# A change to a kernel

A Trainium2 kernel in raw Bass. Each change is traced through the code before it is run; then its result is given, and at the end why.

## The inputs

From the reference program:

~~~python
kernel_name = 'mk_prb_d1_jaxref_r4_1e84d6'
_drawn_inputs = setup_inputs
def setup_inputs(seed: int=0):
    np.random.seed(seed)
    _w = jnp.asarray
    def _L0_attn_setup():
        import jax, jax.numpy as jnp
        import numpy as np
        N_HEADS = 16
        HEAD_DIM = 64
        ROPE_THETA = 10000.0
        EPS = 1e-06
        def _rmsnorm(x, w):
            rms = jnp.sqrt(jnp.mean(jnp.square(x), axis=-1, keepdims=True) + EPS)
            return x / rms * w
        def _rope(x, cos, sin):
            x1, x2 = jnp.split(x, 2, axis=-1)
            return jnp.concatenate([x1 * cos - x2 * sin, x1 * sin + x2 * cos], axis=-1)
        key = jax.random.key(seed)
        ks = jax.random.split(key, 3)
        B, T, C = (2, 512, 256)
        x = jax.random.normal(ks[0], (B, T, C), dtype=jnp.float32)
        wqkv = jax.random.normal(ks[1], (3 * N_HEADS * HEAD_DIM, C), dtype=jnp.float32) * C ** (-0.5)
        wo = jax.random.normal(ks[2], (C, N_HEADS * HEAD_DIM), dtype=jnp.float32) * (N_HEADS * HEAD_DIM) ** (-0.5)
        q_norm_w = jnp.ones((HEAD_DIM,), dtype=jnp.float32)
        k_norm_w = jnp.ones((HEAD_DIM,), dtype=jnp.float32)
        return {'x': x, 'wqkv': wqkv, 'wo': wo, 'q_norm_w': q_norm_w, 'k_norm_w': k_norm_w}
    _L0_attn_in = _L0_attn_setup()
    def _L0_ffn_setup():
        import jax, jax.numpy as jnp
        import numpy as np
        B, S, H, E = (2, 2048, 256, 8)
        SCALE = 0.5
        key = jax.random.key(seed)
        k1, k2 = jax.random.split(key)
        x = jax.random.normal(k1, (B, S, H), dtype=jnp.float32)
        gate_w = jax.random.normal(k2, (E, H), dtype=jnp.float32) * 0.02
        coeff = SCALE * (1.0 + 0.05 * jnp.arange(E, dtype=jnp.float32))
        expert_w = coeff[:, None, None] * jnp.eye(H, dtype=jnp.float32)
        return {'x': x, 'gate_w': gate_w, 'expert_w': expert_w}
    _L0_ffn_in = _L0_ffn_setup()
    _d = {'L0_attn_x': _L0_attn_in['x'], 'L0_attn_wqkv': _L0_attn_in['wqkv'], 'L0_attn_wo': _L0_attn_in['wo'], 'L0_attn_q_norm_w': _L0_attn_in['q_norm_w'], 'L0_attn_k_norm_w': _L0_attn_in['k_norm_w'], 'L0_ffn_gate_w': _L0_ffn_in['gate_w'], 'L0_ffn_expert_w': _L0_ffn_in['expert_w']}
    _x0 = _d['L0_attn_x']
    _d['L0_attn_x'] = jax.random.normal(jax.random.fold_in(jax.random.key(seed), 1), (16, 512, 256), dtype=_x0.dtype)
    del _x0
    return _d
def setup_inputs(seed=0):
    import zlib
    import numpy as np
    out = dict(_drawn_inputs(seed))
    spreads = {'L0_attn_q_norm_w': (1.0, 0.6), 'L0_attn_k_norm_w': (1.0, 0.6)}
    factors = {}
    for name, (base, spread) in spreads.items():
        noise = np.random.default_rng([zlib.crc32(name.encode()), seed]).standard_normal(out[name].shape)
        drawn = base * np.exp(spread * noise) if base else spread * noise
        out[name] = jnp.asarray(drawn.astype(out[name].dtype))
    for name, factor in factors.items():
        out[name] = (out[name] * factor).astype(out[name].dtype)
    return out
~~~

## The kernel

This version passes the check below. Parts that the changes do not touch are left out, as marked.

~~~python
from contextlib import ExitStack
from functools import lru_cache
import numpy as np
import concourse.bass as bass
from concourse import mybir
from concourse.alu_op_type import AluOpType as ALU
ACT = mybir.ActivationFunctionType
AX = mybir.AxisListType
F32 = mybir.dt.float32
F32R = mybir.dt.float32r
BF16 = mybir.dt.bfloat16
U32 = mybir.dt.uint32
I32 = mybir.dt.int32
P = 128
HEADS = 16
D = 64
HEADS_OF_PAIR = 2
PAIRS = HEADS // HEADS_OF_PAIR
SCALE = D ** -0.5
RMS_EPS = 1e-6
LN_EPS = 1e-5
MASKED = -1e30
TERMS = ((0, 0), (0, 1), (1, 0))
ITEMS = (1, 3, 2, 0)
BANKS = 4
GROUP = 2
DEPTH = 3
LAST = (1, 1, 1, 2, 2, 2, 3, 3, 3, 4, 4, 4, 5, 5, 5)
STATS_PAIR = 4
NORM_PAIR = 5
XT_PAIR = 6
START_PAIR = 1
CHOOSE_PAIR = 7
class Seen:
    def __init__(self, eng):
        self.eng, self.n = eng, {}
    def __call__(self, sem, by=1):
        self.n[sem] = self.n.get(sem, 0) + by
        return self.n[sem]
def block_program(nc, x, wqkv_t, wo_t, norm_w, rope_cos, rope_sin, expert_t, out):
    B, T, C = x.shape
    NT = T // P
    NC = C // P
    E = expert_t.shape[2]
    PW = 2 * D
    U = B * PAIRS
    G = B // GROUP
    GT = GROUP * NT
    NS = GT + E - 1
    assert PW == P and E == PAIRS and C == 2 * P and T == 512 and B % GROUP == 0 and GROUP == 2
    x_rows = x.rearrange("b (t p) c -> b p t c", p=P)
    out_rows = out.rearrange("b (t p) c -> b p t c", p=P)
    with ExitStack() as ctx:
        def sb(name, shape, dt=F32):
            return ctx.enter_context(nc.sbuf_tensor(name, shape, dt))
        def sem(name):
            return ctx.enter_context(nc.semaphore(name))
        w_qkv = sb("w_qkv", [P, 2, NC, E + PAIRS * 3 * PW], F32R)
        w_out = sb("w_out", [P, 2, PAIRS, C], F32R)
        t_cos = sb("t_cos", [P, NT, 2, D])
        t_sin = sb("t_sin", [P, NT, 2, D])
        nw = sb("nw", [P, 2, D])
        ident = sb("ident", [P, P])
        ident_b = sb("ident_b", [P, P], BF16)
        mask_b = sb("mask_b", [P, P], BF16)
        counts_i = sb("counts_i", [P, NS], I32)
        tile_no = sb("tile_no", [P, NS])
        thresholds = sb("thresholds", [P, GT])
        tri_b = sb("tri_b", [P, P], BF16)
        ones_b = sb("ones_b", [P, P], BF16)
        before = sb("before", [P, E, E])
        neg_half = sb("neg_half", [P, 2, 4])
        xin = sb("xin", [P, NT, C])
        xn = sb("xn", [P, GROUP, NT, C])
        acc = sb("acc", [P, 4, NT, C])
        xn_t = sb("xn_t", [P, 2, NC, T], F32R)
        ln_stat = sb("ln_stat", [P, NT, 6])
        ln_mv = sb("ln_mv", [P, NT, 2])
        ln_ve = sb("ln_ve", [P, NT])
        ln_rstd = sb("ln_rstd", [P, NT])
        top = sb("top", [P, NT, 8])
        top_i = sb("top_i", [P, NT, 8], U32)
        chosen = sb("chosen", [P, NT])
        onehot = sb("onehot", [P, GT, E])
        onehot_b = sb("onehot_b", [P, (GT + 1) * E], BF16)
        rank = sb("rank", [P, GT + 1, E])
        filled = sb("filled", [P, E, GT])
        tiles_of_e = sb("tiles_of_e", [P, E])
        earlier = sb("earlier", [P, E, E])
        first_tile = sb("first_tile", [P, E])
        end_tile = sb("end_tile", [P, E])
        passed = sb("passed", [P, NS, E])
        tile_expert = sb("tile_expert", [P, NS])
        tile_expert_i = sb("tile_expert_i", [P, 2, NS], I32)
        slot_of_e = sb("slot_of_e", [P, GT, E])
        slot = sb("slot", [P, GT])
        slot_i = sb("slot_i", [P, 2, GT], U32)
        w_tile = sb("w_tile", [P, DEPTH, 2, NC, C], F32R)
        x_rows_s = sb("x_rows_s", [P, DEPTH, C])
        x_cols_s = sb("x_cols_s", [P, DEPTH, 2, NC, P], F32R)
        y_rows_s = sb("y_rows_s", [P, 2, C])
        y_back = sb("y_back", [P, NT, C])
        scores_g = sb("scores_g", [P, NT, E])
# ... lines 104 to 118 left out
        w_dram = nc.dram_tensor("w_dram", [E, P, 2, NC, C], F32).ap()
        x_dram = [nc.dram_tensor(f"x_dram{n}", [NS * P, C], F32).ap() for n in range(2)]
        y_dram = [nc.dram_tensor(f"y_dram{n}", [NS * P, C], F32).ap() for n in range(2)]
        ps_s = [ctx.enter_context(nc.psum_tensor(f"ps_s{i}", [P, 2, 512], F32)) for i in range(2)]
        ps_g = [ctx.enter_context(nc.psum_tensor(f"ps_g{i}", [P, 512], F32)) for i in range(BANKS)]
# ... lines 124 to 127 left out
        s_iota_dve = sem("s_iota_dve")
        s_pool_self = sem("s_pool_self")
        s_dve_self = sem("s_dve_self")
        s_masks_pe = sem("s_masks_pe")
# ... lines 132 to 150 left out
        s_qk_lo = sem("s_qk_lo")
# ... lines 152 to 192 left out
        def live(u):
            return 0 <= u < U
        def pair_of(u):
            return u % PAIRS
        def batch_of(u):
            return u // PAIRS
        def gate_cols(u):
            return E if pair_of(u) == 0 else 0
        def tile(t):
            return slice(t * P, (t + 1) * P)
        def width(k):
            return (ITEMS[k] + 1) * P
        def turns_x(u):
            return pair_of(u) == XT_PAIR and 0 <= batch_of(u) and batch_of(u) + 1 < B
        def ranks_in(u):
            return batch_of(u) // GROUP if live(u) and u % (GROUP * PAIRS) == PAIRS - 1 else None
        def slots_in(u):
            return ranks_in(u - 1)
        @lru_cache(None)
        def sorted_tiles(u):
            found = []
            for g in range(G):
                for s in range(NS):
                    if u == (U - 6 + LAST[s] if g == G - 1 else min(U - 6, g * GROUP * PAIRS + 13 + s)):
                        found.append(g * NS + s)
            return tuple(found)
        def back_in(u):
            for b in range(B):
                g, half = divmod(b, GROUP)
                if u == (U + half if g == G - 1 else g * GROUP * PAIRS + 28 + 3 * half):
                    return b
            return None
        def added_in(u):
            for b in range(B):
                g, half = divmod(b, GROUP)
                if u == (U + 1 + half if g == G - 1 else min(U, g * GROUP * PAIRS + 30 + 3 * half)):
                    return b
            return None
        def projection(u):
            if not 3 <= u < U + 3:
                return None
            return divmod(u - 3, 2)
        def prob_at(k):
            return sum(width(n) for n in range(k))
        def narrow(k):
            return ITEMS[k] <= 1
        def pt_parts(k):
            return ((0, 2),) if narrow(k) else ((0, 1), (1, 2))
        def pt_count(u, k, part):
            return sum(len(pt_parts(n)) for n in range(NT)) * u + sum(len(pt_parts(n)) for n in range(k)) + part + 1
        @lru_cache(None)
        def uses(u):
            found = []
            tiles = sorted_tiles(u)
            if live(u - 1):
                found += ["pt2.0", "pt2.1", "pt3.0"]
            found += [f"xs{i}" for i in tiles[0:2]]
            if live(u + 1):
                found += ["qkv3"]
            if live(u - 1):
                found += ["o"]
            found += [f"ex{i}" for i in tiles[0:1]] + [f"xs{i}" for i in tiles[2:3]]
            found += [f"ex{i}" for i in tiles[1:3]]
            if turns_x(u):
                found += ["xt0", "xt1"]
            if projection(u):
                found += ["proj"]
            if live(u + 1):
                found += ["kt", "qt"]
            if live(u + 2):
                found += ["qkv0"]
            if live(u):
                found += ["pt0.0"]
            if live(u + 2):
                found += ["qkv1", "qkv2"]
            if ranks_in(u) is not None:
                found += ["rank"]
            if live(u):
                found += ["pt1.0", "pt1.1"]
            return tuple(found)
        @lru_cache(None)
        def uses_until(u):
            return NC if u < -1 else uses_until(u - 1) + len(uses(u - 1))
        def g_bank(u, use):
            return (uses_until(u) + uses(u).index(use)) % BANKS
        def qkv_bank(u, t):
            return g_bank(u - 1 if t >= 3 else u - 2, f"qkv{t}")
        def qk_bank(u, n):
            return g_bank(u - 1, ("kt", "qt")[n])
        def xt_bank(b, c):
            return g_bank((b - 1) * PAIRS + XT_PAIR, f"xt{c}") if b else c
        def row_parts(b):
            return (slice(0, 2), slice(2, NT)) if b == B - 1 else (slice(0, NT),)
        def scatters(u):
            for n in range(3):
                g = slots_in(u - 1 - n)
                if g is not None and g < G - 1:
                    return g, range(3 * n, min(3 * n + 3, GT))
            for n in range(2):
                g = slots_in(u - n)
                if g == G - 1:
                    return g, range(NT * n, NT * n + NT)
            return None
        def gathers(u):
            found = []
            for n in range(2):
                b = back_in(u - n)
                if b is not None and b < B - GROUP:
                    found.append((b, range(2 * n, 2 * n + 2)))
                elif b is not None and n == 0:
                    found.append((b, range(NT)))
            return found
        def gathered(b):
            return xn[:, b % GROUP, :, :] if b >= B - GROUP else y_back[:, :, :]
        def back_sem(b):
            return (s_y_last[b % GROUP], 16 * NT) if b >= B - GROUP else (s_y_back[b % 2], NT * loads(b))
        def loads(i, of=2):
            return 16 * (i // of + 1)
        staged = (prob_t[:, :, :, :].rearrange("p a t n -> p (a t n)"), prob[:, :, :].rearrange("p h n -> p (h n)"),
                  acc[:, 0:2, :, :].rearrange("p a t c -> p (a t c)"))
        def weight_chunks():
            stop = (0, E + 3 * PW, E + PAIRS * 3 * PW // 2, E + PAIRS * 3 * PW)
            places = ((0, 0), (0, stop[1]), (0, 2 * stop[1]), (0, stop[1] + stop[2]), (1, 0), (2, 0))
            for n, (to, at) in enumerate(places):
                c, first, last = n % NC, stop[n // NC], stop[n // NC + 1]
                yield w_qkv[:, :, c, first:last], wqkv_t[:, c, first:last], staged[to][:, at:at + last - first]
        wo_raw = acc[:, 2:4, :, :].rearrange("p a t (n c) -> p (a t n) c", c=C)
        we_raw = y_back[:, :, :].rearrange("p (n k) c -> p n k c", n=2)
        @block.sync
        def _(sp):
# ... lines 323 to 349 left out
                    .then_inc(s_w_tile[i % DEPTH], 16)
            def store(i):
                g, s = divmod(i, NS)
                sp.wait_ge(s_ys, i + 1)
                sp.dma_start(y_dram[g % 2][s * P:(s + 1) * P, :], y_rows_s[:, i % 2, :]).then_inc(s_y_stored[i % 2], 16)
            def unit(u):
                if 0 <= u < E:
                    sp.wait_ge(s_we_split, u + 1)
                    sp.dma_start(w_dram[u], w_tile[:, u % 2, :, :, :].bitcast(F32)).then_inc(s_we_stored[u % 2], 16)
                    if u + 2 < E:
                        sp.dma_start(we_raw[:, u % 2, :, :], expert_t[:, :, u + 2, :]).then_inc(s_we_loaded[u % 2], 16)
                b = batch_of(u)
                if live(u) and pair_of(u) == START_PAIR and b + 1 < B:
                    sp.wait_ge(s_x_free, b + 1)
                    sp.dma_start(xin[:, :, :], x_rows[b + 1]).then_inc(s_x_loaded, 16)
                if u == E + 2:
                    for i in range(DEPTH):
                        fetch(i)
                for i in sorted_tiles(u):
                    store(i)
                    if i + DEPTH < G * NS:
                        fetch(i + DEPTH)
                b = added_in(u)
                if b is not None:
                    for n, rows in enumerate(row_parts(b)):
                        sp.wait_ge(s_y_added, b + 1 + n)
                        sp.dma_start(out_rows[b][:, rows, :], acc[:, b % 4, rows, :]).then_inc(s_out_stored[b % 2], 16)
            for u in units:
                unit(u)
            for n in range(2):
                sp.wait_ge(s_out_stored[n], 16 * (B // 2 + n))
        @block.gpsimd
        def _(pool):
            seen = Seen(pool)
            pool.memset(ident[:, :], 0.0)
            pool.memset(ident_b[:, :], 0.0)
            pool.memset(mask_b[:, :], 0.0)
            pool.memset(tri_b[:, :], 0.0)
            pool.memset(ones_b[:, :], 1.0)
            pool.memset(before[:, :, :], 0.0)
            pool.memset(onehot_b[:, GT * E:], 0.0)
            pool.memset(xn[:, 1, 0, :], 0.0).then_inc(s_x_zero, 1)
            pool.memset(neg_half[:, :, :], -0.5)
            pool.memset(qk_sq[:, :, :, D:D + 1], D * RMS_EPS)
            pool.iota(counts_i[:, :], [[1, NS]], base=0, channel_multiplier=0).then_inc(s_pool_self, 1)
            pool.wait_ge(s_pool_self, seen(s_pool_self))
            for m in (ident, ident_b):
                pool.affine_select(out=m[:, :], in_=m[:, :], compare_op=ALU.not_equal, fill=1.0,
                                   base=0, pattern=[[-1, P]], channel_multiplier=1)
            pool.affine_select(out=mask_b[:, :], in_=mask_b[:, :], compare_op=ALU.is_ge, fill=MASKED,
                               base=0, pattern=[[-1, P]], channel_multiplier=1)
            pool.affine_select(out=tri_b[:, :], in_=tri_b[:, :], compare_op=ALU.is_ge, fill=1.0,
                               base=0, pattern=[[-1, P]], channel_multiplier=1).then_inc(s_masks_pe, 1)
            pool.affine_select(out=before[:, :, :], in_=before[:, :, :], compare_op=ALU.is_ge, fill=1.0,
                               base=0, pattern=[[-1, E], [1, E]], channel_multiplier=0)
            pool.tensor_copy(tile_no[:, :], counts_i[:, :]).then_inc(s_iota_dve, 1)
            def row_deviations(b):
                pool.wait_ge(s_var_pool, b + 1)
                pool.tensor_tensor(ln_rstd[:, :], ln_ve[:, :], neg_half[:, 0, :], ALU.pow).then_inc(s_rstd_dve, 1)
            def rotate(u, t):
                cos, sin, rot = [y.rearrange("p (h two d) -> p h two d", two=2, d=D // 2)
                                 for y in (qk_cos[:, t % 2, :], qk_sin[:, t % 2, :], qk_rot[:, t, :])]
                pool.wait_ge(s_products, NT * u + t + 1)
                for a in range(2):
                    r = pool.tensor_tensor(rot[:, :, a, :], cos[:, :, a, :], sin[:, :, 1 - a, :], ALU.add)
                r.then_inc(s_rot, 1)
            def scale(u, ts):
                pool.wait_ge(s_sums, NT * u + ts[-1] + 1)
                pool.tensor_tensor(rms_inv[:, ts[0]:ts[-1] + 1, :], ss[:, ts[0]:ts[-1] + 1, :], neg_half[:, :, :],
                                   ALU.pow).then_inc(s_pool_self, 1)
                pool.wait_ge(s_pool_self, seen(s_pool_self))
                for t in ts:
                    rot = qk_rot[:, t, :].rearrange("p (n d) -> p n d", d=D)
                    r = pool.tensor_tensor(rot, rot, rms_inv[:, t, :].unsqueeze(2).to_broadcast([P, 4, D]), ALU.mult)
                return r
            def scatter_rows(g, ts):
                pool.wait_ge(s_slots, g + 1)
                if g == 0 and ts.start == 0:
                    pool.wait_ge(s_zeroed, 32)
                for t in ts:
                    pool.indirect_dma_start(x_dram[g % 2], bass.IndirectOffsetOnAxis(ap=slot_i[:, g % 2, t:t + 1], axis=0),
                                            xn[:, t // NT, t % NT, :], None).then_inc(s_scattered, 16)
            def gather_rows(b, ts):
                g, half = divmod(b, GROUP)
                for n in range(2):
                    pool.wait_ge(s_y_stored[n], 16 * ((NS * (g + 1) + 1 - n) // 2))
                if 1 <= b < B - GROUP:
                    pool.wait_ge(s_y_added, b)
                for t in ts:
                    at = slot_i[:, g % 2, half * NT + t:half * NT + t + 1]
                    pool.indirect_dma_start(gathered(b)[:, t, :], None, y_dram[g % 2],
                                            bass.IndirectOffsetOnAxis(ap=at, axis=0)).then_inc(back_sem(b)[0], 16)
            def unit(u):
                if live(u + 1):
# ... lines 444 to 460 left out
            for table in (t_cos, t_sin):
                r = pool.tensor_copy(table[:, :, 1, :], table[:, :, 0, :])
            r.then_inc(s_pool_self, 1)
            pool.wait_ge(s_pool_self, seen(s_pool_self))
            for table in (t_cos, t_sin):
                for t in range(NT):
# ... lines 467 to 471 left out
        def _(act):
            def take_xt(b):
                for c in range(NC):
                    act.wait_ge(s_xt, NC * b + c + 1)
                    act.activation(xn_t[:, 0, c, :], ps_g[xt_bank(b, c)][:, :], ACT.Copy).then_inc(s_xt_hi, 1)
            def take_qkv(u, t):
                gate = gate_cols(u)
                ps = ps_g[qkv_bank(u, t)][:, gate:]
                n = NT * u + t
                act.wait_ge(s_qkv, n + 1)
                if n >= 2:
                    act.wait_ge(s_sums, n - 1)
                act.activation(qk_sq[:, t % 2, :, 0:D], ps[:, 0:2 * PW].rearrange("p (n d) -> p n d", d=D), ACT.Square)
                if gate:
                    act.activation(scores_g[:, t, :], ps_g[qkv_bank(u, t)][:, 0:E], ACT.Copy).then_inc(s_gate, 1)
                act.activation(v[:, u % 3, t, :], ps[:, 2 * PW:3 * PW], ACT.Copy).then_inc(s_v, 1)
            def take_qk(u):
                for n, dst in enumerate((k_t, q_t)):
                    act.wait_ge(s_qk_t, 2 * u + n + 1)
                    act.activation(dst[:, 0, :], ps_g[qk_bank(u, n)][:, :], ACT.Copy).then_inc(s_qk_hi, 1)
            def softmax(u, k):
                i, w, n = ITEMS[k], width(k), NT * u + k
                act.wait_ge(s_max, n + 1)
                if n == 0:
                    act.wait_ge(s_w_free, 6)
                for h in range(HEADS_OF_PAIR):
                    r = act.activation(prob[:, h, prob_at(k):prob_at(k) + w], ps_s[n % 2][:, h, 0:w], ACT.Exp, bias=neg_max[:, i, h:h + 1],
                                       scale=1.0, accum_out=row_sum[:, u % 2, k, h:h + 1])
                    r.then_inc(s_prob, 1)
            def take_pt(u, k):
                i, w = ITEMS[k], width(k)
                if u == 0 and k == 0:
                    act.wait_ge(s_w_free, 4)
                for part, (h0, h1) in enumerate(pt_parts(k)):
                    act.wait_ge(s_pt, pt_count(u, k, part))
                    act.activation(prob_t[:, h0:h1, 0:i + 1, tile(i)],
                                   ps_g[g_bank(u + k // 2, f"pt{k}.{part}")][:, 0:(h1 - h0) * w].rearrange("p (h j q) -> p h j q",
                                                                                                 h=h1 - h0, q=P),
                                   ACT.Copy).then_inc(s_prob_t, 1)
            def scale_probs(u, k):
                n, w = NT * u + k, width(k)
                act.wait_ge(s_inv, 2 * u + k // 2 + 1)
                for h in range(HEADS_OF_PAIR):
                    r = act.activation(prob[:, h, prob_at(k):prob_at(k) + w], prob[:, h, prob_at(k):prob_at(k) + w], ACT.Copy, scale=sum_inv[:, k, h:h + 1])
                r.then_inc(s_narrow, 1)
            def split_weights(n):
                act.wait_ge(s_wo_loaded, 16)
                act.activation(w_out[:, 0, n, :], wo_raw[:, n, :], ACT.Copy)
                act.wait_ge(s_we_loaded[n % 2], loads(n))
                if n >= 2:
                    act.wait_ge(s_we_stored[n % 2], loads(n - 2))
                act.activation(w_tile[:, n % 2, 0, :, :], we_raw[:, n % 2, :, :], ACT.Copy).then_inc(s_split_hi, 1)
            def take_o(u):
                act.wait_ge(s_o, u + 1)
                act.activation(o_t[:, 0, u % 4, :], ps_g[g_bank(u + 1, "o")][:, :], ACT.Copy).then_inc(s_o_hi, 1)
            def take_xs(u, i):
                act.wait_ge(s_xs_t, i + 1)
                act.activation(x_cols_s[:, i % DEPTH, 0, :, :].rearrange("p c t -> p (c t)"), ps_g[g_bank(u, f"xs{i}")][:, 0:C],
                               ACT.Copy).then_inc(s_xs_hi, 1)
            def take_ys(u, i):
                act.wait_ge(s_expert, i + 1)
                if i >= 2:
                    act.wait_ge(s_y_stored[i % 2], loads(i - 2))
                act.activation(y_rows_s[:, i % 2, :], ps_g[g_bank(u, f"ex{i}")][:, 0:C], ACT.Copy).then_inc(s_ys, 1)
            def unit(u):
                tiles = sorted_tiles(u)
                if live(u - 1):
                    take_pt(u - 1, 2)
                    take_pt(u - 1, 3)
                for i in tiles[0:2]:
                    take_xs(u, i)
                if live(u + 1):
                    take_qkv(u + 1, 3)
                if live(u):
                    softmax(u, 0)
                    softmax(u, 1)
                if live(u - 1):
                    take_o(u - 1)
                if u == -1:
                    for n in range(2, 6):
                        high_weights(n)
                for i in tiles[0:1]:
                    take_ys(u, i)
                for i in tiles[2:3]:
                    take_xs(u, i)
                if live(u):
                    scale_probs(u, 0)
                if turns_x(u):
                    take_xt(batch_of(u) + 1)
                for i in tiles[1:3]:
                    take_ys(u, i)
                if 0 <= u < E:
                    split_weights(u)
                if live(u + 1):
                    take_qk(u + 1)
                if live(u):
                    softmax(u, 2)
                if live(u + 2):
                    take_qkv(u + 2, 0)
                if live(u):
                    take_pt(u, 0)
                if live(u + 2):
                    take_qkv(u + 2, 1)
                if live(u):
                    softmax(u, 3)
                if live(u + 2):
                    take_qkv(u + 2, 2)
                if live(u):
                    scale_probs(u, 3)
                    take_pt(u, 1)
            def high_weights(n):
                dst, src, raw = tuple(weight_chunks())[n]
                act.wait_ge(w_loaded[n], 16)
                act.activation(dst[:, 0, :], raw, ACT.Copy).then_inc(s_w_hi, 1)
            high_weights(0)
            high_weights(1)
            take_xt(0)
            for u in units:
                unit(u)
        @block.tensor
        def _(pe):
            until = [() for _ in range(BANKS)]
            def bank(i, *released):
                for sem, n in until[i]:
                    pe.wait_ge(sem, n)
                until[i] = released
                return ps_g[i]
            def product(ps, lhs, rhs, parts):
                for c in parts:
                    for a, b in TERMS:
                        r = pe.matmul(ps, lhs(a, c), rhs(b, c), start=(c == parts[0] and (a, b) == TERMS[0]),
                                      stop=(c == parts[-1] and (a, b) == TERMS[-1]))
                return r
            def transpose_xn(b):
                pe.wait_ge(s_xn_pe, b + 1)
                for c in range(NC):
                    ps = bank(xt_bank(b, c), (s_xt_lo, NC * b + c + 1))
                    for t in range(NT):
                        r = pe.transpose(ps[:, tile(t)], xn[:, b % GROUP, t, tile(c)], ident[:, :])
                    r.then_inc(s_xt, 1)
            def qkv(u, t):
                b, gate = batch_of(u), gate_cols(u)
                at = E - gate + pair_of(u) * 3 * PW
                if pair_of(u) == 0 and t == 0:
                    pe.wait_ge(s_xt_lo, NC * (b + 1))
                if u in (1, PAIRS // 2) and t == 0:
                    pe.wait_ge(s_w_free, 4 if u == 1 else 6)
                n = NT * u + t
                product(bank(qkv_bank(u, t), (s_products, n + 1))[:, 0:gate + 3 * PW], lambda a, c: xn_t[:, a, c, tile(t)],
                        lambda w, c: w_qkv[:, w, c, at:at + gate + 3 * PW], range(NC)).then_inc(s_qkv, 1)
            def transpose_xs(u, i):
                pe.wait_ge(s_xs_loaded[i % DEPTH], loads(i, DEPTH))
                ps = bank(g_bank(u, f"xs{i}"), (s_xs_lo, i + 1))
                for c in range(NC):
                    r = pe.transpose(ps[:, tile(c)], x_rows_s[:, i % DEPTH, tile(c)], ident[:, :])
                r.then_inc(s_xs_t, 1)
            def expert(u, i):
                pe.wait_ge(s_xs_lo, i + 1)
                pe.wait_ge(s_w_tile[i % DEPTH], loads(i, DEPTH))
                product(bank(g_bank(u, f"ex{i}"), (s_ys, i + 1))[:, 0:C], lambda a, c: x_cols_s[:, i % DEPTH, a, c, :],
                        lambda w, c: w_tile[:, i % DEPTH, w, c, :], range(NC)).then_inc(s_expert, 1)
            def ranks(u):
                g, n = ranks_in(u), (GT + 1) * E
                pe.wait_ge(s_onehot, GROUP * (g + 1))
                ps = bank(g_bank(u, "rank"), (s_rank_taken, g + 1))
                pe.matmul(ps[:, 0:n], tri_b[:, :], onehot_b[:, :], start=True, stop=False, skip_group_check=True)
                for back in range(1, GT + 1):
                    r = pe.matmul(ps[:, back * E:n], ones_b[:, :], onehot_b[:, 0:n - back * E], start=False,
                                  stop=(back == GT), skip_group_check=True)
                r.then_inc(s_rank, 1)
            def project(u):
                group, half = projection(u)
                pe.wait_ge(s_o_lo, 2 * group + 2)
                pe.wait_ge(s_wo_split, pair_of(2 * group) + 2)
                ps = bank(g_bank(u, "proj"), (s_proj_added, u - 2))
                for t in (2 * half, 2 * half + 1):
                    r = product(ps[:, (t % 2) * C:(t % 2 + 1) * C], lambda a, n: o_t[:, a, (2 * group + n) % 4, tile(t)],
                                lambda w, n: w_out[:, w, pair_of(2 * group + n), :], range(2))
                r.then_inc(s_proj, 1)
            def transpose_qk(u):
                pe.wait_ge(s_scaled, u + 1)
                for n in range(2):
                    ps = bank(qk_bank(u, n), (s_qk_lo, 2 * u + n + 1))
                    for t in range(NT):
                        r = pe.transpose(ps[:, tile(t)], qk_rot[:, t, tile(1 - n)], ident[:, :])
                    r.then_inc(s_qk_t, 1)
            def scores(u, k0):
                n0 = NT * u + k0
                if k0 == 0:
                    pe.wait_ge(s_qk_lo, 2 * (u + 1))
                if n0 >= 2:
                    pe.wait_ge(s_prob, 2 * n0)
                for n in (n0, n0 + 1):
                    i = ITEMS[n - NT * u]
                    for h in range(HEADS_OF_PAIR):
                        pe.matmul(ps_s[n % 2][:, h, tile(i)], ident_b[:, :], mask_b[:, :], start=True, stop=False,
                                  skip_group_check=True)
                for n in (n0, n0 + 1):
                    i, w = ITEMS[n - NT * u], width(n - NT * u)
                    for m, (a, b) in enumerate(TERMS):
                        for h in range(HEADS_OF_PAIR):
                            rows = slice(h * D, (h + 1) * D)
                            r = pe.matmul(ps_s[n % 2][:, h, 0:w], q_t[rows, a, tile(i)], k_t[rows, b, 0:w],
                                          start=False, stop=(m == 2), skip_group_check=True)
                    r.then_inc(s_scores, 1)
            def transpose_probs(u, k):
                n = NT * u + k
                pe.wait_ge(s_narrow if narrow(k) else s_wide, 2 * u + k // 2 + 1)
                for part, (h0, h1) in enumerate(pt_parts(k)):
                    ps = bank(g_bank(u + k // 2, f"pt{k}.{part}"), (s_prob_t, pt_count(u, k, part)))
                    for h in range(h0, h1):
                        for j in range(ITEMS[k] + 1):
                            r = pe.transpose(ps[:, tile((h - h0) * (ITEMS[k] + 1) + j)], prob[:, h, prob_at(k) + j * P:prob_at(k) + (j + 1) * P], ident[:, :])
                    r.then_inc(s_pt, 1)
            def values(u):
                pe.wait_ge(s_prob_t, pt_count(u, NT - 1, 0))
                ps = bank(g_bank(u + 1, "o"), (s_o_lo, u + 1))
                for j in range(NT):
                    for h in range(HEADS_OF_PAIR):
                        rows = slice(h * D, (h + 1) * D)
                        r = pe.matmul(ps[rows, j * P:], v[:, u % 3, j, rows], prob_t[:, h, j, j * P:],
                                      start=(j == 0), stop=(j == NT - 1), skip_group_check=True)
                r.then_inc(s_o, 1)
            def unit(u):
                tiles = sorted_tiles(u)
                if live(u):
                    scores(u, 0)
                if live(u - 1):
                    transpose_probs(u - 1, 2)
                    transpose_probs(u - 1, 3)
                for i in tiles[0:2]:
                    transpose_xs(u, i)
                if live(u + 1):
                    qkv(u + 1, 3)
                if live(u - 1):
                    values(u - 1)
                for i in tiles[0:1]:
                    expert(u, i)
                for i in tiles[2:3]:
                    transpose_xs(u, i)
                if live(u):
                    scores(u, 2)
                for i in tiles[1:3]:
                    expert(u, i)
                if turns_x(u):
                    transpose_xn(batch_of(u) + 1)
                if projection(u):
                    project(u)
                if live(u + 1):
                    transpose_qk(u + 1)
                if live(u + 2):
                    qkv(u + 2, 0)
                if live(u):
                    transpose_probs(u, 0)
                if live(u + 2):
                    qkv(u + 2, 1)
                    qkv(u + 2, 2)
                if ranks_in(u) is not None:
                    ranks(u)
                if live(u):
                    transpose_probs(u, 1)
            pe.wait_ge(s_masks_pe, 1)
            transpose_xn(0)
            pe.wait_ge(s_w_free, 2)
            for u in units:
                unit(u)
        @block.vector
        def _(dve):
            seen = Seen(dve)
            def own(r):
                r.then_inc(s_dve_self, 1)
                dve.wait_ge(s_dve_self, seen(s_dve_self))
            def row_stats(b):
                if b >= 1:
                    dve.wait_ge(s_x_loaded, 16 * b)
                for t in range(NT):
                    r = dve.bn_stats(ln_stat[:, t, :], xin[:, t, :])
                own(r)
                for t in range(NT):
                    r = dve.bn_aggr(ln_mv[:, t, :], ln_stat[:, t, :])
                own(r)
                dve.tensor_scalar(ln_ve[:, :], ln_mv[:, :, 1], LN_EPS, None, ALU.add).then_inc(s_var_pool, 1)
            def normalise_x(b):
                dve.wait_ge(s_rstd_dve, b + 1)
                if b == 1:
                    dve.wait_ge(s_zeroed, 32)
                if b >= GROUP:
                    dve.wait_ge(s_scattered, 16 * GT * (b // GROUP))
                for t in range(NT):
                    r = dve.tensor_scalar(xn[:, b % GROUP, t, :], xin[:, t, :], ln_mv[:, t, 0:1], ln_rstd[:, t:t + 1],
                                          ALU.subtract, ALU.mult)
                r.then_inc(s_xn_pe, 1)
            def take_xt(b):
                for c in range(NC):
                    dve.wait_ge(s_xt_hi, NC * b + c + 1)
                    dve.tensor_tensor(xn_t[:, 1, c, :], ps_g[xt_bank(b, c)][:, :],
                                      xn_t[:, 0, c, :].bitcast(F32), ALU.subtract).then_inc(s_xt_lo, 1)
            def start_rows(b):
                if b >= 4:
                    dve.wait_ge(s_out_stored[b % 2], loads(b - 4))
                dve.tensor_tensor(acc[:, b % 4, :, :], xin[:, :, :], xn[:, b % GROUP, :, :], ALU.add).then_inc(s_x_free, 1)
            def choose(b):
# ... lines 774 to 780 left out
                own(dve.tensor_copy(chosen[:, :], top_i[:, :, 0]))
                at = b % GROUP * NT
                for t in range(NT):
                    r = dve.tensor_scalar(onehot[:, at + t, :], tile_no[:, 0:E], chosen[:, t:t + 1], None, ALU.is_equal)
                own(r)
                dve.tensor_copy(onehot_b[:, at * E:(at + NT) * E], onehot[:, at:at + NT, :].rearrange("p t e -> p (t e)"))\
                    .then_inc(s_onehot, 1)
            def take_rank(u):
                g = ranks_in(u)
                dve.wait_ge(s_rank, g + 1)
                dve.tensor_copy(rank[:, :, :].rearrange("p t e -> p (t e)"), ps_g[g_bank(u, "rank")][:, 0:(GT + 1) * E])\
                    .then_inc(s_rank_taken, 1)
# ... lines 793 to 805 left out
            def find_tiles(g):
                own(dve.tensor_tensor(end_tile[:, :], first_tile[:, :], tiles_of_e[:, :], ALU.add))
                own(dve.tensor_tensor(passed[:, :, :], tile_no[:, :].unsqueeze(2).to_broadcast([P, NS, E]),
                                      end_tile[:, :].unsqueeze(1).to_broadcast([P, NS, E]), ALU.is_ge))
                own(dve.tensor_reduce(tile_expert[:, :], passed[:, :, :], AX.X, ALU.add))
                own(dve.tensor_scalar(tile_expert[:, :], tile_expert[:, :], float(E - 1), None, ALU.min))
                dve.tensor_copy(tile_expert_i[:, g % 2, :], tile_expert[:, :]).then_inc(s_tiles, 1)
            def take_xs(u, i):
                dve.wait_ge(s_xs_hi, i + 1)
                dve.tensor_tensor(x_cols_s[:, i % DEPTH, 1, :, :].rearrange("p c t -> p (c t)"),
                                  ps_g[g_bank(u, f"xs{i}")][:, 0:C],
                                  x_cols_s[:, i % DEPTH, 0, :, :].rearrange("p c t -> p (c t)").bitcast(F32), ALU.subtract)\
                    .then_inc(s_xs_lo, 1)
            def add_experts(b, rows):
                dve.wait_ge(*back_sem(b))
                dve.wait_ge(s_proj_added, PAIRS * b + (PAIRS if rows.stop == NT else PAIRS - 1))
                dve.tensor_tensor(acc[:, b % 4, rows, :], acc[:, b % 4, rows, :], gathered(b)[:, rows, :], ALU.add)\
                    .then_inc(s_y_added, 1)
            def split_weights(n):
                dve.wait_ge(s_split_hi, n + 1)
                dve.tensor_tensor(w_out[:, 1, n, :], wo_raw[:, n, :], w_out[:, 0, n, :].bitcast(F32), ALU.subtract)\
                    .then_inc(s_wo_split, 1)
                dve.tensor_tensor(w_tile[:, n % 2, 1, :, :], we_raw[:, n % 2, :, :], w_tile[:, n % 2, 0, :, :].bitcast(F32),
                                  ALU.subtract).then_inc(s_we_split, 1)
            def rope_products(u, t):
                n, gate = NT * u + t, gate_cols(u)
                dve.wait_ge(s_v, n + 1)
                if n >= 2:
                    dve.wait_ge(s_rot, n - 1)
                src = ps_g[qkv_bank(u, t)][:, gate:gate + 2 * PW].rearrange("p (n h d) -> p n h d", n=2, h=2)
                for dst, table in ((qk_cos, t_cos), (qk_sin, t_sin)):
                    r = dve.tensor_tensor(dst[:, t % 2, :].rearrange("p (n h d) -> p n h d", n=2, h=2), src,
                                          table[:, t, :, :].unsqueeze(2).to_broadcast([P, 2, 2, D]), ALU.mult)
                r.then_inc(s_products, 1)
                dve.tensor_reduce(ss[:, t, :], qk_sq[:, t % 2, :, :], AX.X, ALU.add).then_inc(s_sums, 1)
            def take_qk(u):
                for n, dst in enumerate((k_t, q_t)):
                    dve.wait_ge(s_qk_hi, 2 * u + n + 1)
                    dve.tensor_tensor(dst[:, 1, :], ps_g[qk_bank(u, n)][:, :], dst[:, 0, :].bitcast(F32), ALU.subtract)\
                        .then_inc(s_qk_lo, 1)
            def row_max(u, k):
                i, w = ITEMS[k], width(k)
                dve.wait_ge(s_scores, NT * u + k + 1)
                dve.tensor_reduce(neg_max[:, i, :], ps_s[(NT * u + k) % 2][:, :, 0:w], AX.X, ALU.max, negate=True).then_inc(s_max, 1)
            def scale_probs(u, k0):
                dve.wait_ge(s_prob, 2 * (NT * u + k0 + 2))
                dve.reciprocal(sum_inv[:, k0:k0 + 2, :], row_sum[:, u % 2, k0:k0 + 2, :]).then_inc(s_inv, 1)
                dve.wait_ge(s_inv, 2 * u + k0 // 2 + 1)
                for k in (k0, k0 + 1):
                    if not narrow(k):
                        n, w = NT * u + k, width(k)
                        for h in range(HEADS_OF_PAIR):
                            r = dve.tensor_scalar(prob[:, h, prob_at(k):prob_at(k) + w], prob[:, h, prob_at(k):prob_at(k) + w], sum_inv[:, k, h:h + 1], None,
                                                  ALU.mult)
                        r.then_inc(s_wide, 1)
            def take_o(u):
                dve.wait_ge(s_o_hi, u + 1)
                dve.tensor_tensor(o_t[:, 1, u % 4, :], ps_g[g_bank(u + 1, "o")][:, :], o_t[:, 0, u % 4, :].bitcast(F32), ALU.subtract)\
                    .then_inc(s_o_lo, 1)
            def take_projection(u):
                group, half = projection(u)
                b, i = batch_of(2 * group), g_bank(u, "proj")
                rows = slice(2 * half, 2 * half + 2)
                dve.wait_ge(s_proj, u - 2)
                if u >= 5:
                    dve.wait_ge(s_proj_added, u - 4)
                dve.tensor_tensor(acc[:, b % 4, rows, :], ps_g[i][:, :].rearrange("p (t c) -> p t c", c=C),
                                  acc[:, b % 4, rows, :], ALU.add).then_inc(s_proj_added, 1)
            def unit(u):
                tiles = sorted_tiles(u)
                if live(u):
                    row_max(u, 0)
                    row_max(u, 1)
                for i in tiles[0:2]:
                    take_xs(u, i)
                if live(u + 1):
# ... lines 882 to 902 left out
                if live(u):
                    scale_probs(u, 0)
                for i in tiles[2:3]:
                    take_xs(u, i)
                if live(u - 1):
                    take_o(u - 1)
                if live(u):
                    row_max(u, 2)
# ... lines 911 to 915 left out
                if b is not None:
                    for rows in row_parts(b):
                        add_experts(b, rows)
                if live(u + 1):
                    take_qk(u + 1)
# ... lines 921 to 933 left out
            def low_weights(n):
                dst, src, raw = tuple(weight_chunks())[n]
                dve.wait_ge(s_w_hi, n + 1)
                dve.tensor_tensor(dst[:, 1, :], raw, dst[:, 0, :].bitcast(F32), ALU.subtract)\
                    .then_inc(s_w_free, 1)
# ... lines 939 to 947 left out
            for u in units:
                unit(u)
def rope_tables(T, half):
    f = np.float32
    expo = (np.arange(0, 2 * half, 2, dtype=f) / f(2 * half)).astype(np.float64)
    inv = (1.0 / (10000.0 ** expo).astype(f).astype(np.float64)).astype(f)
    ang = (np.arange(T, dtype=f)[:, None] * inv).astype(np.float64)
    return np.cos(ang).astype(f), np.sin(ang).astype(f)
def kernel(**inputs):
# ... lines 957 to 959 left out
    B, T, C = x.shape
# ... lines 961 to 977 left out
    arrays = {f"in_{k}": np.ascontiguousarray(a) for k, a in arrays.items()}
    nc = bacc.Bacc("TRN2", target_bir_lowering=False, num_devices=1)
    args = [nc.dram_tensor(k, a.shape, mybir.dt.from_np(a.dtype), kind="ExternalInput").ap() for k, a in arrays.items()]
    args.append(nc.dram_tensor("out", x.shape, F32, kind="ExternalOutput").ap())
# ... lines 982 to 985 left out
~~~

## The check

Each version is built for the chip and then run in the instruction-level simulator with its race detector on. The run must end, and the outputs must be finite and agree with the reference within bounds. A version can fail by a data race, a semaphore race, a deadlock, NaN or inf, wrong values, a read of memory that it has not written, or a refusal by the build. The simulator fills memory that was never written with NaN and refuses most reads of bytes that still belong to an earlier tile.

## Change 1, to the kernel above

~~~diff
--- before.py
+++ after.py
@@ -63,6 +63,8 @@
         ident = sb("ident", [P, P])
         ident_b = sb("ident_b", [P, P], BF16)
         mask_b = sb("mask_b", [P, P], BF16)
+        ident_x = sb("ident_x", [P, P], BF16)
+        mask_x = sb("mask_x", [P, P], BF16)
         counts_i = sb("counts_i", [P, NS], I32)
         tile_no = sb("tile_no", [P, NS])
         thresholds = sb("thresholds", [P, GT])
@@ -249,9 +251,9 @@
             found += [f"xs{i}" for i in tiles[0:2]]
             if live(u + 1):
                 found += ["qkv3"]
+            found += [f"ex{i}" for i in tiles[0:1]] + [f"xs{i}" for i in tiles[2:3]]
             if live(u - 1):
                 found += ["o"]
-            found += [f"ex{i}" for i in tiles[0:1]] + [f"xs{i}" for i in tiles[2:3]]
             found += [f"ex{i}" for i in tiles[1:3]]
             if turns_x(u):
                 found += ["xt0", "xt1"]
@@ -384,6 +386,8 @@
             pool.memset(ident[:, :], 0.0)
             pool.memset(ident_b[:, :], 0.0)
             pool.memset(mask_b[:, :], 0.0)
+            pool.memset(ident_x[:, :], 0.0)
+            pool.memset(mask_x[:, :], 0.0)
             pool.memset(tri_b[:, :], 0.0)
             pool.memset(ones_b[:, :], 1.0)
             pool.memset(before[:, :, :], 0.0)
@@ -398,6 +402,17 @@
                                    base=0, pattern=[[-1, P]], channel_multiplier=1)
             pool.affine_select(out=mask_b[:, :], in_=mask_b[:, :], compare_op=ALU.is_ge, fill=MASKED,
                                base=0, pattern=[[-1, P]], channel_multiplier=1)
+            pool.affine_select(out=ident_x[:, 0:D], in_=ident_x[:, 0:D], compare_op=ALU.not_equal, fill=1.0,
+                               base=-D, pattern=[[-1, D]], channel_multiplier=1)
+            pool.affine_select(out=ident_x[:, D:P], in_=ident_x[:, D:P], compare_op=ALU.not_equal, fill=1.0,
+                               base=0, pattern=[[-1, D]], channel_multiplier=1)
+            pool.affine_select(out=mask_x[:, 0:D], in_=mask_x[:, 0:D], compare_op=ALU.is_ge, fill=MASKED,
+                               base=-D, pattern=[[-1, D]], channel_multiplier=1)
+            pool.affine_select(out=mask_x[:, D:P], in_=mask_x[:, D:P], compare_op=ALU.is_ge, fill=MASKED,
+                               base=0, pattern=[[-1, D]], channel_multiplier=1).then_inc(s_pool_self, 1)
+            pool.wait_ge(s_pool_self, seen(s_pool_self))
+            pool.affine_select(out=mask_x[:, D:P], in_=mask_x[:, D:P], compare_op=ALU.is_ge, fill=MASKED,
+                               base=D - 1, pattern=[[0, D]], channel_multiplier=-1)
             pool.affine_select(out=tri_b[:, :], in_=tri_b[:, :], compare_op=ALU.is_ge, fill=1.0,
                                base=0, pattern=[[-1, P]], channel_multiplier=1).then_inc(s_masks_pe, 1)
             pool.affine_select(out=before[:, :, :], in_=before[:, :, :], compare_op=ALU.is_ge, fill=1.0,
@@ -545,8 +560,6 @@
                 if live(u):
                     softmax(u, 0)
                     softmax(u, 1)
-                if live(u - 1):
-                    take_o(u - 1)
                 if u == -1:
                     for n in range(2, 6):
                         high_weights(n)
@@ -554,6 +567,8 @@
                     take_ys(u, i)
                 for i in tiles[2:3]:
                     take_xs(u, i)
+                if live(u - 1):
+                    take_o(u - 1)
                 if live(u):
                     scale_probs(u, 0)
                 if turns_x(u):
@@ -661,11 +676,14 @@
                     pe.wait_ge(s_qk_lo, 2 * (u + 1))
                 if n0 >= 2:
                     pe.wait_ge(s_prob, 2 * n0)
-                for n in (n0, n0 + 1):
-                    i = ITEMS[n - NT * u]
-                    for h in range(HEADS_OF_PAIR):
-                        pe.matmul(ps_s[n % 2][:, h, tile(i)], ident_b[:, :], mask_b[:, :], start=True, stop=False,
-                                  skip_group_check=True)
+                for half in range(2):
+                    for n in (n0, n0 + 1):
+                        at = ITEMS[n - NT * u] * P
+                        for h in range(HEADS_OF_PAIR):
+                            ident_h, mask_h = ((ident_b, mask_b), (ident_x, mask_x))[h]
+                            rows = slice((h ^ half) * D, (h ^ half) * D + D)
+                            pe.matmul(ps_s[n % 2][:, h, at + half * D:at + P], ident_h[rows, :], mask_h[rows, half * D:P],
+                                      start=(half == 0), stop=False, skip_group_check=True)
                 for n in (n0, n0 + 1):
                     i, w = ITEMS[n - NT * u], width(n - NT * u)
                     for m, (a, b) in enumerate(TERMS):
@@ -703,12 +721,12 @@
                     transpose_xs(u, i)
                 if live(u + 1):
                     qkv(u + 1, 3)
-                if live(u - 1):
-                    values(u - 1)
                 for i in tiles[0:1]:
                     expert(u, i)
                 for i in tiles[2:3]:
                     transpose_xs(u, i)
+                if live(u - 1):
+                    values(u - 1)
                 if live(u):
                     scores(u, 2)
                 for i in tiles[1:3]:
~~~

### Trace

1. The diff, hunk by hunk.
 - Adds `ident_x` and `mask_x`, each [128,128] BF16 in SBUF.
 - `uses(u)`: "o" moves behind `ex0` and `xs2`, so `g_bank` changes for units that have tiles.
 - Pool memsets for the two tensors.
 - Five `affine_select` calls, with one extra `s_pool_self` increment and wait.
 - ACT: `take_o(u - 1)` moves behind `take_ys` of tile 0 and `take_xs` of tile 2.
 - PE `scores`: each 128-row mask matmul becomes two 64-row matmuls into the same `ps_s` bank.
 - PE: `values(u - 1)` moves behind `expert` of tile 0 and `transpose_xs` of tile 2.

2. Space. Growth is 2 × 128 × 2 = 512 bytes per partition. Part of the allocation list (lines 104 to 118) is left out, so the total cannot be formed exactly. The printed tensors plus the shapes implied by use (`prob` 10240, `prob_t` 16384, `o_t` 16384) come to roughly 208 thousand bytes, against about 208 KiB (about 212,800) usable. No overflow is shown.

3. Contents of `ident_x`. Columns 0..63 get 1 where -64 + k - j = 0, so k = j + 64. Columns 64..127 get 1 where k = j with j local, so column = k + 64. Hence ident_x[k, m] = 1 exactly for m = (k + 64) mod 128, a half swap.

4. Contents of `mask_x`. Columns 0..63 keep 0 where k - 64 >= n. For k = 64 + m this is m >= n, the causal rule. Rows k < 64 there are wholly MASKED. Columns 64 + n first keep 0 where k >= n; for k < 64, standing for m = k + 64, that is m >= column. The second select keeps entries where 63 - k >= 0, so rows 64..127 become MASKED. These stand for m < 64 against columns >= 64, which must be masked. Are the wrong MASKED values in rows 0..63, columns 0..63 ever read? With h = 1, half = 1, the rows are 0..63 and the columns `half * D:P` = 64..127, so they are not.

5. The sum in PSUM, h = 0. Half 0 takes rows 0..63 of `ident_b` and `mask_b`. Output rows m < 64 get mask_b[m, 0:128], and rows m >= 64 get 0. Half 1 takes rows 64..127 and adds mask_b[m, 64:128] for m >= 64, and 0 to the others. Columns 0..63 for m >= 64 remain 0, and the mask is 0 there because m >= n. For h = 1, half 0 uses rows 64..127 and yields m = 0..63; half 1 uses rows 0..63 and yields m = 64..127 over columns 64..127. Both heads get the former mask exactly.

6. Accumulation bits. Take k0 = 0: ITEMS gives i = 1 then i = 3, so at = 128 and 384. Half 0 has `start=True`, M = 128, and writes columns at..at+127. Per the Trainium skill's PSUM page, this clears the bits of the whole bank and sets those of the written columns. Half 1 has `start=(half == 0)`, which is False, and writes at+64..at+127, where bits are set, so it adds. The score matmuls over 0:w, with w = 256 or 512, overwrite below `at` and add above. For k0 = 2, i = 2 and 0 behave alike. Each h has its own 512-column bank, so no start clears another head's group.

7. Row tiles. The skill's PSUM page warns that TensorE writes from different row tiles into one bank may collide if simultaneous. Do these overlap? Call the banks A0, A1 (n0) and B0, B1 (n0+1). Issue order is A0 row 0, A1 row 64, B0 row 0, B1 row 64; then A0 row 64, A1 row 0, B0 row 64, B1 row 0. Neighbours that may run together always target different banks. The second A0 write is on row group 64 and streams behind B1, 128 columns on that same group, while the first A0 streamed alongside A1. The next switch is A0 from row 64 back to the score on row 0: that score queues behind A1 and B1 on row group 0, each 64 columns, while A0's half 1 streamed one slot earlier. The skill's tensor page states that matmuls start and end in program order. For B0 and B1 the three score terms of A lie between. Spacing keeps the writes apart, though no semaphore does; some doubt stays over how strictly a detector treats it.

8. Pool ordering. Both memsets precede the `iota` that increments `s_pool_self`, and the wait on it precedes the selects. The two writes of mask_x[:, 64:128] are separated by the new increment and wait. `seen(s_pool_self)` counts one more on the same counter object, so later waits in `scale` move with it. PE reads after `pe.wait_ge(s_masks_pe, 1)`, whose increment sits on the `tri_b` select behind all new selects. Each Pool core runs its share in order, and completion needs all cores, so the new tensors are written by then. Pattern step 0 with `channel_multiplier=-1` is a plain affine expression.

9. Bank order. With three tiles the unit's uses are pt2.0, pt2.1, pt3.0, xs0, xs1, qkv3, ex0, xs2, o, ex1, ex2. PE issues transpose_probs, xs0, xs1, qkv3, expert 0, xs2, values, then experts 1 and 2: the same sequence. Four banks rotate: ex0 reuses pt3.0 (freed by `s_prob_t`), xs2 reuses xs0 (`s_xs_lo`), o reuses xs1 (`s_xs_lo`), ex1 reuses qkv3 (`s_products`), ex2 reuses ex0 (`s_ys`). The use four after o waits on `s_o_lo`. Without tiles the order is unchanged.

10. Does the new order close a cycle? ACT runs softmax 0 and 1, `take_ys`, `take_xs` 2, `take_o`, then `scale_probs`. PE signals s_expert, s_xs_t, s_o in that order. DVE prints `scale_probs(u, 0)`, `take_xs` of tiles[2:3], then `take_o`, agreeing with it. DVE's `s_prob` comes from ACT's softmax 0 and 1, which precede the moved items. PE's `scores(u, 2)` needs only those softmaxes. DVE lines 882 to 902 are left out, but the printed calls form no cycle.

11. Reuse of buffers read by the later `values(u - 1)`. `prob_t` is overwritten by ACT `take_pt(u, 0)`, and v[:, (u+2) % 3], the same slot as u - 1, by `take_qkv(u + 2, 0)`. Both follow ACT's `take_o(u - 1)` with `act.wait_ge(s_o, u + 1)`, here on s_o >= u. The intervening `take_qkv(u + 1, 3)` writes another slot. `o_t` has four slots, and its reader, the projection, waits on `s_o_lo`.

12. Weighing. Mask values, bits, bank rotation and handshakes all close. The riskiest new access is the half-1 mask matmul adding into a bank from the other row group; the `(h ^ half)` interleave together with program-order matmuls closes it. The forecast is that the version passes, with a small remaining chance of a reported PSUM conflict.

Verdict before the run: it passes the check (chance of passing: 82 in 100).

### Result

The version failed with a data race.

~~~text
PsumBankConflict: PSUM bank conflict (core 0): PE WRITE(ps_s0) and the earlier PE WRITE(ps_s0) both use PSUM bank 0, partitions 0-31, and nothing orders them: the earlier instruction is PE instruction #59 and engine PE is only synchronized with PE instructions through #40. PSUM collision: two Tensor Engine matmuls from different row tiles (stationary operands at SBUF partitions 0 and 64, tiling mode 64x128) write the same PSUM bank quadrant (partitions 0-127 and 0-127) without ordering. The PE array runs different row tiles of one tiling mode concurrently; on trn2 this is NRT error 1004 (PSUM_COLLISION) at 4 or more fp32 columns per matmul and silently wrong sums at 1-2 columns.
Prior Instruction I-13948 :  PE Matmult wait:S[s_qk_lo]>=2 out=[dt.float32@ps_s0_set+128:[[1024, 128], [1, 128]]] in=[dt.bfloat16@mask_b_set:[[128, 64], [1, 128]], dt.bfloat16@ident_b_set:[[128, 64], [1, 128]]] start_tensor_calc=True stop_tensor_calc=False tile_size=(64, 128) tile_position=(0, 0) 
Current Instruction I-13952 :  PE Matmult out=[dt.float32@ps_s0_set+192:[[1024, 128], [1, 64]]] in=[dt.bfloat16@mask_b_set+8256:[[128, 64], [1, 64]], dt.bfloat16@ident_b_set+8192:[[128, 64], [1, 128]]] start_tensor_calc=False stop_tensor_calc=False tile_size=(64, 128) tile_position=(64, 0) 
~~~

## Trying a fix

The message names two PE writes to `ps_s0`, bank 0, head 0. The prior one is half 0: `ident_b`/`mask_b` rows 0..63, output from column 128, row tile (0, 0). The current one is half 1: rows 64..127, columns from 192, row tile (64, 0). `slice((h ^ half) * D, ...)` moves each head to the other row tile between halves. Step 7 relied on spacing and program order, which order nothing between row tiles. The score matmuls on `slice(h * D, (h + 1) * D)` would meet half 1 in the same way, for both heads and both `k0`. With these 64-row matmuls and no wait or explicit drain at the switches, each bank needs one row tile throughout. `ident_x` and `mask_x` hold the swapped halves, so the rows can follow `h` and the tables `h ^ half`; a semaphore would need waits at both switches.

~~~diff
--- before.py
+++ after.py
@@ -681,6 +681,6 @@
                         at = ITEMS[n - NT * u] * P
                         for h in range(HEADS_OF_PAIR):
-                            ident_h, mask_h = ((ident_b, mask_b), (ident_x, mask_x))[h]
-                            rows = slice((h ^ half) * D, (h ^ half) * D + D)
+                            ident_h, mask_h = ((ident_b, mask_b), (ident_x, mask_x))[h ^ half]
+                            rows = slice(h * D, (h + 1) * D)
                             pe.matmul(ps_s[n % 2][:, h, at + half * D:at + P], ident_h[rows, :], mask_h[rows, half * D:P],
                                       start=(half == 0), stop=False, skip_group_check=True)
~~~

Head 0 reads rows 0..63 of `mask_b`, then of `mask_x` for outputs 64..127; head 1 reads rows 64..127 of `mask_x`, then of `mask_b`. Both sums give the causal mask, and masks and scores of a head share one row tile. The wrong corner of `mask_x`, rows 0..63 by columns 0..63, stays unread. No count or space changes. The remaining risk is a later fault in the moved `take_o` and `values`, which the early stop could have hidden. Chance of passing: 88 in 100.

The patched version passed the check.

The pass bears out the cause: with the rows following `h`, each head's mask and score matmuls stay on one row tile of `ps_s`, so there is no switch of row tile left to order there. It cures the fault and keeps the half-row matmuls, giving up only the row swap between halves. The moves of `take_o` and `values` ran inside the patched version, not alone; it was not run on a chip.

## Why change 1 failed

The deciding rule is in the message and on the Trainium skill's PSUM page: matmuls from different row tiles of one tiling mode may not write one bank quadrant at once, and software has to order them.

Before the change each mask matmul took all 128 rows of `ident_b` and `mask_b`, and the 64-row score matmuls of a head kept to one row tile. That is likely what protected these lines.

Whether a chip would be harmed is unclear: the rule is real there, but 128-column matmuls on row group 64 stand between the pair, and actual overlap was not run.

The trace in hindsight. Step 7 named the exact hazard and pair, then closed it with "Spacing keeps the writes apart, though no semaphore does". It took in-order start and end, plus the matmuls in between, as ordering. The skill's PSUM page asks for synchronization by software, and its tensor page has different row groups running concurrently, so program order does not separate two writes. The printed `(h ^ half)` with an unchanged `h` in the output, and no wait between the halves, showed it before the run.

Step 12 repeats the error by saying the interleave "together with program-order matmuls closes it". Step 7 also passed over the return of h = 0 to row 0 for its score matmul on the strength of queueing; the patched version removes that crossing as well.

Steps 3 to 5 hold for the contents and sums.

To carry over. When matmuls use row tiles of the array, check that all matmuls of one tiling mode that write one PSUM bank quadrant, in the same columns or in others, keep the same row tile, or that a wait or an explicit drain orders the switch; matmuls issued in between are not a wait.
